# A change to a kernel

A Trainium2 kernel in raw Bass. Each change is traced through the code before it is run; then its result is given, and at the end why.

## The inputs

From the reference program:

~~~python
kernel_name = 'mk_perceiver_d1_seqx_r2_420c5b'
~~~

The reference program's inputs, by name, type and shape:

~~~text
x: float32 [8, 64, 512]
ctx_1024: float32 [8, 1601, 512]
L0_xattn_Wq: float32 [512, 512]
L0_xattn_Wk: float32 [512, 512]
L0_xattn_Wv: float32 [512, 512]
L0_xattn_gru_wih: float32 [1536, 512]
L0_xattn_gru_whh: float32 [1536, 512]
L0_xattn_gru_bih: float32 [1536]
L0_xattn_gru_bhh: float32 [1536]
L0_xattn_slot_norm_w: float32 [512]
L0_xattn_input_norm_w: float32 [512]
L0_attn_Wqkv: float32 [1536, 512]
L0_attn_bqkv: float32 [1536]
L0_attn_Wo: float32 [512, 512]
L0_attn_bo: float32 [512]
L0_ffn_router_w: float32 [512, 8]
L0_ffn_router_b: float32 [8]
L0_ffn_routed_w1: float32 [8, 512, 256]
L0_ffn_routed_w3: float32 [8, 512, 256]
L0_ffn_routed_w2: float32 [8, 256, 512]
L0_ffn_shared_w1: float32 [2, 512, 256]
L0_ffn_shared_w3: float32 [2, 512, 256]
L0_ffn_shared_w2: float32 [2, 256, 512]
~~~

## The kernel

This version passes the check below. Parts that the changes do not touch are left out, as marked.

~~~python
from contextlib import ExitStack
import concourse.bass as bass
from concourse import mybir
F32 = mybir.dt.float32
F16 = mybir.dt.float16
BF16 = mybir.dt.bfloat16
I32 = mybir.dt.int32
ALU = mybir.AluOpType
ACT = mybir.ActivationFunctionType
AX = mybir.AxisListType.X
P = 128
B, K, D, M = 8, 64, 512, 1601
DC = D // P
# ... lines 14 to 17 left out
ITERS = 3
# ... lines 19 to 21 left out
ROWS = B * K
RT = ROWS // P
WS = 128.0
# ... lines 25 to 28 left out
HC = 16
HD = D // HC
# ... lines 31 to 34 left out
NE, NS = 8, 2
HH = 2
# ... lines 37 to 72 left out
def layernorm(dve, st, src, dst, stats, mv, small, ready):
    for t in range(RT):
        n = st(dve.bn_stats(stats[:, t], src[:, t]))
    st.after(n)
    for t in range(RT):
        n = st(dve.bn_aggr(mv[:, t], stats[:, t]))
    st.after(n)
    normalise(dve, st, src, dst, mv, small, ready)
def normalise(dve, st, src, dst, mv, small, ready):
# ... lines 82 to 84 left out
    for t in range(RT):
        dve.tensor_scalar(dst[:, t], src[:, t], mv[:, t, 0:1], rstd[:, t:t + 1], ALU.subtract,
                          ALU.mult).then_inc(ready, 1)
def split_passes(lhs, rhs):
    return [(lhs(0), rhs(0)), (lhs(0), rhs(1)), (lhs(1), rhs(0))]
# ... lines 90 to 101 left out
def recurrence(nc, c, dram, slots, rows, big, e):
    cleared = []
    with ExitStack() as ctx:
# ... lines 105 to 140 left out
        rz = [scratch[:, n, 0:512] for n in range(2)]
        cand = [scratch[:, n, 512:768].rearrange("p (c k) -> p c k", c=DC) for n in range(2)]
        h_squared = cand
        chunk_sum = [scratch[:, n, 768:832] for n in range(2)]
        diff = [scratch[:, n, 0:256].rearrange("p (c k) -> p c k", c=DC) for n in range(2)]
        in_unit1 = unit[1][:].rearrange("p s d -> p (s d)")
        raw_at = [in_unit1.bitcast(F32)[:, j * DC * D:(j + 1) * DC * D].rearrange("p (c d) -> p c d", c=DC) for j in range(3)]
        wqkv_raw = [raw_at[1], raw_at[2], raw_at[0]]
        in_whhT = whhT[:].rearrange("p a c m -> p (a c m)")
        w_qk = in_whhT[:, 0:16 * D].rearrange("p (j i c d) -> p j i c d", j=2, i=2, c=DC)
        wqkv_s = [w_qk[:, 0], w_qk[:, 1], in_unit1[:, 18 * D:].rearrange("p (i c d) -> p i c d", i=2, c=DC)]
        wihT = unit[2][:].rearrange("p s d -> p (s d)")[:, 0:2 * DC * G3].rearrange("p (i c g) -> p i c g", i=2, c=DC)
        wih_raw = words(ctxT[0])[:, 0:GC * D].rearrange("p (g d) -> p g d", g=GC)
        whh_halves = ctxT[1][:].rearrange("p c m -> p (c m)").rearrange("p (s d) -> p s d", d=D)
        f32row = in_whhT[:, 16 * D:20 * D].bitcast(F32).rearrange("p (i d) -> p i d", i=2)
        xr = scratch[:].rearrange("p n w -> p (n w)").rearrange("p (t d) -> p t d", t=RT)
        h0_rows = in_whhT[:, 0:4 * 2 * D].bitcast(F32).rearrange("p (t d) -> p t d", t=RT)
        early = qa[:].rearrange("p n w -> p (n w)").bitcast(F32)
        w_in_row, bias_rows = early[:, 0:D], early[:, D:D + P]
        bias_hi = early[:, D + P:D + P + P // 2].bitcast(F16)
        vec_rows = early[0:2 * DC, D + P + P // 2:D + 2 * P + P // 2]
        w_slot, w_in = vecs[:, 0:DC], vecs[:, DC:2 * DC]
        score = [e.psum[:, 2 * n:2 * n + 2].rearrange("p a b -> p (a b)") for n in range(2)]
# ... lines 164 to 169 stand in the diff
            return score[0][:, 512 * (t % 2):512 * (t % 2) + 512]
        def raw_tile(b, t):
            return tail[:] if t == MT - 1 else unit[b % 3][:, 2 * t + 2:2 * t + 4].rearrange("p s d -> p (s d)").bitcast(F32)
        def high_half(b, t):
            return unit[b % 3][:, hi_at(t)]
        def low_half(b, t):
            return unit[b % 3][:, lo_at(t)]
        def first_of(b):
            return h0_rows[:, b // 2].rearrange("p (c n k) -> p n c k", c=DC, n=2)[:, b % 2] if b < 2 else h_next[:]
        def result(b):
            return slots[:, b // 2, :, b % 2 * K:b % 2 * K + K] if b >= 6 else diff[b % 2]
        wqk_in, wv_in, small_in, bias_in, x_in, whh_in = (sem(n) for n in ("wqk_in", "wv_in", "small_in", "bias_in", "x_in", "whh_in"))
        wih_in = [sem(f"wih_in{g}") for g in range(3)]
        consts_done, picks, zeroed = sem("consts_done"), sem("picks"), sem("zeroed")
        vecs_turned, vecs_out, bias_out = sem("vecs_turned"), sem("vecs_out"), sem("bias_out")
        qkv_hi, qkv_split = sem("qkv_hi"), sem("qkv_split")
        turned, turned_hi, turned_lo = sem("turned"), sem("turned_hi"), sem("turned_lo")
        folded, folded_f32, folded_hi, folded_lo = (sem(n) for n in ("folded", "folded_f32", "folded_hi", "folded_lo"))
        whh_hi, whh_lo = sem("whh_hi"), sem("whh_lo")
        whh_turned = [sem(f"whh_turned{g}") for g in range(2)]
        xn_ready, xT_done, h0_ready = (sem(n) for n in ("xn_ready", "xT_done", "h0_ready"))
        h0_stored = sem("h0_stored")
# ... lines 192 to 241 left out
        def _(sp):
# ... lines 243 to 250 left out
            def turn_context(b):
                n = b % 2
                if b >= 2:
                    sp.wait_ge(scored[n], ITERS * (b // 2))
                for g, (first, end) in enumerate(TURNS):
                    highs, lows = before_half(end)
                    sp.wait_ge(tile_high, b * MT + highs)
                    sp.wait_ge(tile_low, b * MT + lows)
                    sp.dma_start_transpose(ctxT[n][:, DC * first:DC * end], unit[b % 3][:, first:end].rearrange("p s d -> p (s d)"))\
                        .then_inc(tile_turned[n][g], 16)
            sp.dma_start(wqkv_raw[0], dram.Wq.rearrange("(c p) d -> p c d", p=P)).then_inc(wqk_in, 16)
            sp.dma_start(wqkv_raw[1], dram.Wk.rearrange("(c p) d -> p c d", p=P)).then_inc(wqk_in, 16)
            sp.dma_start(w_in_row, dram.input_norm_w.partition_broadcast(P)).then_inc(small_in, 16)
            sp.dma_start(xr, dram.x.rearrange("b k d -> (b k) d").rearrange("(t p) d -> p t d", p=P)).then_inc(x_in, 16)
            sp.dma_start(wqkv_raw[2], dram.Wv.rearrange("(c p) d -> p c d", p=P)).then_inc(wv_in, 16)
            def load_wih(g):
                sp.dma_start(wih_raw[:, DC * g:DC * (g + 1)], dram.gru_wih[g * D:(g + 1) * D, :]
                             .rearrange("(c p) d -> p c d", p=P)).then_inc(wih_in[g], 16)
            load_wih(0)
            sp.wait_ge(zeroed, 2)
            load_context(0)
            load_tail(0)
            load_wih(1)
# ... lines 274 to 280 stand in the diff
            sp.wait_ge(tile_low, MT)
            load_tail(1)
            for g, (first, end, highs, lows) in enumerate(((0, 16, 9, 7), (16, 2 * GC, GC, GC))):
                if g == 0:
                    sp.wait_ge(h0_stored, 16)
                    sp.wait_ge(h_lo[1], 1)
                sp.wait_ge(whh_hi, highs)
                sp.wait_ge(whh_lo, lows)
                sp.dma_start_transpose(whhT[:, first:end].rearrange("p a c m -> p (a c) m"),
                                       whh_halves[:, first:end].rearrange("p s d -> p (s d)")).then_inc(whh_turned[g], 16)
            sp.wait_ge(folded, NF)
            load_context(2)
            for g in range(2):
                sp.wait_ge(whh_turned[g], 16)
            turn_context(1)
            sp.wait_ge(tile_low, 2 * MT)
            load_tail(2)
            for b in range(2, B):
                turn_context(b)
                if b + 1 < B:
                    sp.wait_ge(updated[b % 2], ITERS * (b // 2))
                    load_context(b + 1)
                    sp.wait_ge(tile_low, (b + 1) * MT)
# ... lines 304 to 316 left out
        def _(pool):
            for at, src in ((0, dram.slot_norm_w), (DC, dram.input_norm_w)):
                pool.dma_start(vec_rows[at:at + DC, :], src.rearrange("(c p) -> c p", p=P)).then_inc(vec_in, 16)
# ... lines 320 to 328 left out
            for half in range(2):
                at = 32 * half
                for dst, src in ((0, bih[0:2 * DC]), (2 * DC, bhh[0:2 * DC]), (4 * DC, bhh[2 * DC:GC]), (5 * DC, bih[2 * DC:GC])):
                    pool.dma_start(bias_rows[at + dst:at + dst + src.shape[0], :], src).then_inc(bias_in, 16)
# ... lines 333 to 335 left out
            for part, (first, others) in enumerate(((0, (2 * DC, 32, 32 + 2 * DC)), (4 * DC, (32 + 4 * DC,)))):
                pool.tensor_copy(c.pick[:, part], one_of(first)).then_inc(picks, 1)
                for k, other in enumerate(others):
                    pool.wait_ge(picks, 4 * part + k + 1)
                    pool.tensor_tensor(c.pick[:, part], c.pick[:, part], one_of(other), ALU.add).then_inc(picks, 1)
            st = Steps(pool, pool_done)
            def norms(b):
                pool.wait_ge(rows_seeded, b + 1)
                rsqrt_on(pool, st, ssq[:], rrow[:], rtmp[:], rpoly[:], normed)
            def slot_root(n, step):
                v, y, t, u = (root[n][:, j] for j in range(4))
                pool.wait_ge(seeded[n], step)
                rsqrt_on(pool, st, v, y, t, u, rooted[n])
            norms(0)
            slot_root(0, 1)
            pool.wait_ge(folded, NF)
            pool.dma_start(unit[1][:, 18:HALVES].rearrange("p s d -> p (s d)").bitcast(F32),
                           dram.ctx[1][8 * P:12 * P, :].rearrange("(p t) d -> p (t d)", t=4)).then_inc(late_in, 16)
            slot_root(1, 1)
            norms(1)
            slot_root(0, 2)
            for r in range(1, ROUNDS):
                if r > 1:
                    slot_root(1, r)
                for name in ("w4", "w7"):
                    if name == "w7" and r + 2 < ROUNDS:
                        slot_root(0, r + 2)
                    if norms_in(r, name) is not None:
# ... lines 364 to 375 stand in the diff
            def b_row(f):
                act.wait_ge(folded, f + 1)
                act.activation(fold_dst(f, 0), fold_bank(f), ACT.Copy, scale=w_in[:, f % DC:f % DC + 1]).then_inc(folded_hi, 1)
            def turned_block(t):
                act.wait_ge(turned, t + 1)
                act.activation(wihT[:, 0, :, t * P:(t + 1) * P], turn_bank(t).rearrange("p (c g) -> p c g", c=DC), ACT.Copy,
                               scale=WS).then_inc(turned_hi, 1)
            def x_out(t):
                act.wait_ge(xT_done, t + 1)
                act.copy(h0_rows[:, t], x_bank(t)).then_inc(h0_ready, 1)
            def whh_high(a, b):
                act.wait_ge(whh_in, 16)
                for g in range(a, b):
                    if g >= 2:
                        act.wait_ge(whh_lo, g - 1)
                    act.activation(whh_halves[:, whh_hi_at(g)], whh_raw(g), ACT.Copy, scale=WS).then_inc(whh_hi, 1)
            def squared(b, first, end):
                for t in range(first, end):
                    if t == 0:
                        act.wait_ge(ctx_in[b % 3], 16 * (3 * (b // 3) + 3 - (b % 3 == 1)))
                    if b == 1 and t == 8:
                        act.wait_ge(late_in, 16)
                    if t == MT - 1:
# ... lines 399 to 403 left out
            def high_tiles(b, first, end):
                for t in range(first, end):
# ... lines 406 to 409 left out
                    act.activation(high_half(b, t), raw_tile(b, t), ACT.Copy, scale=rrow[:, t:t + 1]).then_inc(tile_high, 1)
            def slots_out(n, src):
                act.copy(hs[n][:, 0], src).then_inc(h_hi[n], 1)
                act.activation(h_squared[n], src, ACT.Square).then_inc(h_sq[n], 1)
# ... lines 414 to 425 left out
            def exponentials(n, step):
                act.wait_ge(shifted[n], step)
                act.activation(e32[n], e32[n], ACT.Exp, scale=SLOT_SCALE).then_inc(expd[n], 1)
# ... lines 429 to 431 left out
            def gates_out(n, step):
                act.wait_ge(gated[n], step)
                act.activation(rz[n], gate[n][:, 0, :], ACT.Tanh, scale=0.5 / WS).then_inc(rz_tanh[n], 1)
                act.wait_ge(cand_sum[n], step)
                act.activation(cand[n], cand[n], ACT.Tanh, scale=1.0 / WS).then_inc(cand_tanh[n], 1)
# ... lines 437 to 450 left out
            def one_round(r):
# ... lines 452 to 457 left out
                if both:
                    exponentials(0, r + 1)
                    place(r, "w0")
                    attn_high(0, r + 1)
                place(r, "w4")
                if not both:
                    act.wait_ge(updated[0], ITERS * PAIRS)
                    w_high(act, big, e.psum[:, w_bank[0]], wT_half(0, 0), 0)
                exponentials(1, r)
                place(r, "w5")
                attn_high(1, r)
                place(r, "w2")
                if not both:
                    for j in range(1, DC):
                        w_high(act, big, e.psum[:, w_bank[j]], wT_half(j, 0), j)
                if both:
                    gates_out(0, r + 1)
                    slots_on(0, r + 1)
                place(r, "w3")
                place(r, "w7")
                gates_out(1, r)
                slots_on(1, r)
# ... lines 480 to 490 stand in the diff
            squared(0, 0, 4)
            for t in range(4, 8):
                turned_block(t)
                squared(0, t, t + 1)
            for t in range(RT):
                x_out(t)
            first_slots(0)
            first_slots(1)
            for t in range(8, GC):
                turned_block(t)
                squared(0, t, t + 1)
            squared(0, MT - 1, MT)
            act.wait_ge(h0_ready, RT)
            act.dma_start(h0_d.rearrange("p t c n k -> p (t c n k)"), h0_rows.rearrange("p t d -> p (t d)")).then_inc(h0_stored, 16)
            act.wait_ge(vecs_out, 1)
            for i in range(GC):
                b_row(DC + i)
                high_tiles(0, min(2 * i, MT), min(2 * i + 2, MT))
                if i >= GC // 2:
                    whh_high(2 * i - GC, 2 * i - GC + 2)
                    squared(1, i - GC // 2, i - GC // 2 + 1)
                if i == 9:
                    exponentials(0, 1)
            act.wait_ge(h0_stored, 16)
            load_next(2)
            squared(1, 6, 8)
            attn_high(0, 1)
            squared(1, 8, MT)
            high_tiles(1, 0, 10)
            gates_out(0, 1)
            slots_on(0, 1)
            high_tiles(1, 10, MT)
            for r in range(1, ROUNDS):
                one_round(r)
# ... lines 525 to 535 stand in the diff
                                         wihT[:, 0, :, t * P:(t + 1) * P], ALU.mult, ALU.subtract).then_inc(turned_lo, 1)
            def a_row(f):
# ... lines 538 to 545 stand in the diff
                dve.wait_ge(folded_hi, f + 1)
                dve.scalar_tensor_tensor(fold_dst(f, 1), fold_bank(f), w_in[:, f % DC:f % DC + 1], fold_dst(f, 0),
                                         ALU.mult, ALU.subtract).then_inc(folded_lo, 1)
            def whh_low(a, b):
                for g in range(a, b):
                    dve.wait_ge(whh_hi, g + 1)
                    if g == GC - 1:
                        dve.wait_ge(whh_lo, g)
                    dve.scalar_tensor_tensor(whh_halves[:, whh_lo_at(g)], whh_raw(g), WS, whh_halves[:, whh_hi_at(g)],
                                             ALU.mult, ALU.subtract).then_inc(whh_lo, 1)
            def norms(b):
                dve.wait_ge(squares, (b + 1) * MT)
                st.after(st(dve.tensor_scalar(ssq[:], ssq[:], 1.0 / D, RMS_EPS, ALU.mult, ALU.add)))
                root_seed(dve, st, ssq[:], rrow[:], rows_seeded)
            def low_tiles(b, first, end):
                for t in range(first, end):
                    dve.wait_ge(tile_high, b * MT + t + 1)
                    if t == MT - 1:
                        dve.wait_ge(tile_low, b * MT + t)
                    dve.scalar_tensor_tensor(low_half(b, t), raw_tile(b, t), rrow[:, t:t + 1], high_half(b, t),
                                             ALU.mult, ALU.subtract).then_inc(tile_low, 1)
            def slots_low(n, event):
                if event > ITERS * PAIRS:
                    return
                src = h[n] if (event - 1) % ITERS else first_of(2 * ((event - 1) // ITERS) + n)
                dve.wait_ge(h_hi[n], event)
                dve.tensor_tensor(hs[n][:, 1], src, hs[n][:, 0], ALU.subtract).then_inc(h_lo[n], 1)
# ... lines 573 to 577 left out
            def seed(n, step):
                v, y = (root[n][:, j] for j in range(2))
                dve.wait_ge(sq_summed[n], step)
                st.after(st(dve.tensor_scalar(v, score[n][:, 448:512], WS * WS / D, RMS_EPS * WS * WS, ALU.mult, ALU.add)))
                root_seed(dve, st, v, y, seeded[n])
            def q_out(n, step):
# ... lines 584 to 586 left out
                st.after(st(dve.tensor_tensor(q32[n], score[n][:, 512:768].rearrange("p (c k) -> p c k", c=DC),
                                              y.unsqueeze(1).to_broadcast([P, DC, K]), ALU.mult)))
                st.after(st(dve.tensor_copy(qs[n][:, 0], q32[n])))
                dve.tensor_tensor(qs[n][:, 1], q32[n], qs[n][:, 0], ALU.subtract).then_inc(q_split[n], 1)
            def softmax_shift(n, step):
                s = score[n][:, 0:MT * K].rearrange("p (t k) -> p t k", k=K)
# ... lines 593 to 596 left out
                dve.tensor_tensor(e32[n], s, rowmax[n].unsqueeze(2).to_broadcast([P, MT, K]),
                                  ALU.subtract).then_inc(shifted[n], 1)
# ... lines 599 to 609 left out
            def softmax_low(n, step):
                dve.wait_ge(attn_hi[n], step)
                dve.wait_ge(attn_summed[n], step)
                dve.tensor_tensor(attn[n][1], e32[n], attn[n][0], ALU.subtract).then_inc(attn_lo[n], 1)
            def total_out(n, step):
                r = attn_sum[n]
                dve.wait_ge(total_done[n], step)
                st.after(st(dve.tensor_scalar(r, score[n][:, 960:1024], RMS_EPS * AS, None, ALU.add)))
                return st(dve.reciprocal(r, r))
            def update_out(n, step, inverted):
# ... lines 620 to 622 left out
                st.after(st(dve.tensor_tensor(q32[n], score[n][:, 0:256].rearrange("p (c k) -> p c k", c=DC),
                                              r.unsqueeze(1).to_broadcast([P, DC, K]), ALU.mult)))
                st.after(st(dve.tensor_copy(qs[n][:, 0], q32[n])))
                dve.tensor_tensor(qs[n][:, 1], q32[n], qs[n][:, 0], ALU.subtract).then_inc(u_split[n], 1)
# ... lines 627 to 631 left out
            def new_slots(n, step):
# ... lines 633 to 635 left out
                st.after(st(dve.tensor_tensor(diff[n], h[n], cand[n], ALU.subtract)))
# ... lines 637 to 643 left out
            def one_round(r):
# ... lines 645 to 673 left out
                place(r, "w2")
                if both:
                    candidate(0, r + 1)
                inverted = total_out(1, r)
                if not both:
                    for t in range(DONE):
                        norm_tile(dve, rows, rows_n, e, ln_small, t, big.xn_ready)
                    for j in range(DC):
                        w_low(dve, big, e.psum[:, w_bank[j]], wT_half(j, 1), wT_half(j, 0), j)
                if both:
                    new_slots(0, r + 1)
                    slots_low(0, r + 2)
                    chunk_sums(0, r + 2)
                update_out(1, r, inverted)
                if r + 2 < ROUNDS:
                    seed(0, r + 2)
                row_norms(r, "w7")
                place(r, "w3")
                place(r, "w7")
                if r + 2 < ROUNDS:
                    q_out(0, r + 2)
                candidate(1, r)
# ... lines 696 to 721 stand in the diff
            for t in range(4, 8):
                turned_block(t)
            dve.wait_ge(bias_in, 8 * 16)
            st.after(st(dve.tensor_scalar(bias_hi, bias_rows, WS, None, ALU.mult)))
            dve.tensor_copy(c.bias16[:], bias_hi).then_inc(bias_out, 1)
            dve.wait_ge(bias_out, 1)
            dve.scalar_tensor_tensor(c.bias16[32:64, :], bias_rows[32:64, :], WS, bias_hi[32:64, :], ALU.mult,
                                     ALU.subtract).then_inc(bias_out, 1)
            slots_low(0, 1)
            slots_low(1, 1)
            chunk_sums(0, 1)
            chunk_sums(1, 1)
            for t in range(8, GC):
                turned_block(t)
            norms(0)
            seed(0, 1)
            for i in range(GC):
                b_row(DC + i)
                low_tiles(0, min(2 * i, MT), min(2 * i + 2, MT))
                if i == 3:
                    q_out(0, 1)
                if i >= GC // 2:
# ... lines 744 to 755 left out
            slots_low(0, 2)
            chunk_sums(0, 2)
            low_tiles(1, 10, MT)
            seed(0, 2)
            q_out(0, 2)
            for r in range(1, ROUNDS):
                one_round(r)
        @block.tensor
        def _(pe):
            def turn(t):
                if t % DC == 0:
                    pe.wait_ge(wih_in[t // DC], 16)
                if t >= 4:
                    pe.wait_ge(turned_lo, t - 3)
                for dc in range(DC):
                    mm = pe.transpose(turn_bank(t)[:, dc * P:(dc + 1) * P], wih_raw[:, t, dc * P:(dc + 1) * P], c.ident32[:])
                mm.then_inc(turned, 1)
            def fold(f, lhs, rhs):
                if f >= 2:
                    pe.wait_ge(folded_f32 if f - 2 < DC else folded_lo, f - 1)
                n = 0
                for ec in range(DC):
                    for a, b in split_passes(lambda i: lhs(i, ec), lambda i: rhs(i, ec)):
# ... lines 779 to 789 stand in the diff
                pe.wait_ge(xn_ready, t + 1)
                if t >= 2:
                    pe.wait_ge(h0_ready, t - 1)
                for dc in range(DC):
                    mm = pe.transpose(x_bank(t)[:, dc * P:(dc + 1) * P], xr[:, t, dc * P:(dc + 1) * P], c.ident32[:])
                mm.then_inc(xT_done, 1)
            def chunks(dst, weights, operand, start):
                for o in range(len(dst)):
                    for dc in range(DC):
                        for a, b in split_passes(lambda i: weights(i, dc, o), lambda i: operand[:, i, dc]):
                            mm = pe.matmul(dst[o], a, b, start=start, stop=True, skip_group_check=True)
                            start = False
                return mm
            def slot_squares(n, step):
                pe.wait_ge(chunks_summed[n], step)
                pe.matmul(score[n][:, 448:512], c.ones32[:], chunk_sum[n], start=True, stop=True, skip_group_check=True)\
                    .then_inc(sq_summed[n], 1)
            def query(n, step):
                pe.wait_ge(h_hi[n], step)
                pe.wait_ge(h_lo[n], step)
                chunks([score[n][:, 512 + o * K:512 + (o + 1) * K] for o in range(DC)],
                       lambda i, dc, o: A[:, i, dc, o * P:(o + 1) * P], hs[n], True).then_inc(q_done[n], 1)
            def gate_cols(n, g):
# ... lines 813 to 825 left out
            def scores(n, step, first=0, end=MT):
# ... lines 827 to 829 left out
                for t in range(first, end):
# ... lines 831 to 834 left out
                    for dc in range(DC):
                        for a, q in split_passes(lambda i: ctxT[n][:, DC * (lo_at if i else hi_at)(t) + dc], lambda i: qs[n][:, i, dc]):
                            mm = pe.matmul(score[n][:, t * K:(t + 1) * K], a, q, start=(k == 0), stop=(k == 3 * DC - 1),
                                           skip_group_check=True)
                            k += 1
                if end == MT:
                    mm.then_inc(scored[n], 1)
            def update(n, step):
                b = 2 * ((step - 1) // ITERS) + n
                pe.wait_ge(attn_summed[n], step)
                pe.matmul(score[n][:, 960:1024], c.ones32[:], attn_sum[n], start=True, stop=True, skip_group_check=True)\
# ... lines 846 to 849 left out
                for dc in range(DC):
                    for t in range(MT):
                        live = TAIL if t == MT - 1 else P
                        for a, q in split_passes(lambda i: (low_half if i else high_half)(b, t)[0:live, dc * P:(dc + 1) * P],
                                                 lambda i: attn[n][i][0:live, t]):
                            mm = pe.matmul(score[n][:, dc * K:(dc + 1) * K], a, q, start=first, stop=True,
                                           skip_group_check=True)
                            first = False
                mm.then_inc(updated[n], 1)
# ... lines 859 to 879 left out
                    query(1, r)
                hidden_rz(1)
                scores(1, r)
                if both:
                    update(0, r + 1)
                    hidden_n(0)
                hidden_n(1)
                if both:
                    inputs(0, r + 1)
                else:
                    pe.wait_ge(big.x_rows, DONE)
                    for j in range(1, DC):
                        turn_rows(pe, c, e.psum[:, w_bank[j]], wqkv_in_rows[:, j], big.turned)
                update(1, r)
                if r + 2 < ROUNDS:
                    slot_squares(0, r + 2)
                    query(0, r + 2)
                inputs(1, r)
                if not both:
                    pe.wait_ge(big.turned_lo, DC)
                    for t in range(DONE):
                        pe.wait_ge(big.xn_ready, t + 1)
                        turn_rows(pe, c, e.psum[:, x_bank_of[t]], rows_n[:, t], big.x_turned)
# ... lines 903 to 914 stand in the diff
                turn(t)
            slot_squares(0, 1)
            query(0, 1)
            for i in range(GC):
                b_row(DC + i)
                if i == 9:
                    scores(0, 1)
            pe.wait_ge(folded_lo, NF)
            slot_squares(1, 1)
            query(1, 1)
            update(0, 1)
            pe.wait_ge(bias_out, 2)
            pe.wait_ge(picks, 6)
            pe.wait_ge(whh_turned[0], 16)
            biases(0, 0)
            hidden(0, 0, 7)
            pe.wait_ge(whh_turned[1], 16)
            hidden(0, 7, 8)
            hidden_n(0)
            inputs(0, 1)
            slot_squares(0, 2)
            query(0, 2)
            for r in range(1, ROUNDS):
# ... lines 938 to 947 left out
def layernorm_tiles(dve, st, rows, xn, e, small, first, end):
    for t in range(first, end):
        n = st(dve.bn_stats(e.stats[:, t], rows[:, t]))
    st.after(n)
    for t in range(first, end):
        n = st(dve.bn_aggr(e.mv[:, t], e.stats[:, t]))
# ... lines 954 to 957 left out
def norm_tile(dve, rows, xn, e, small, t, ready):
    dve.tensor_scalar(xn[:, t], rows[:, t], e.mv[:, t, 0:1], small[:, 1, t:t + 1], ALU.subtract, ALU.mult).then_inc(ready, 1)
# ... lines 960 to 962 left out
def turn_rows(pe, c, bank, src, done):
    for dc in range(DC):
        mm = pe.transpose(bank[:, dc * P:(dc + 1) * P], src[:, dc * P:(dc + 1) * P], c.ident32[:])
    mm.then_inc(done, 1)
def w_high(act, big, bank, dst, j):
    act.wait_ge(big.turned, j + 1)
    act.activation(dst, bank.rearrange("p (c g) -> p c g", c=DC), ACT.Copy, scale=WS).then_inc(big.turned_hi, 1)
def w_low(dve, big, bank, dst, high, j):
    dve.wait_ge(big.turned_hi, j + 1)
    dve.scalar_tensor_tensor(dst, bank.rearrange("p (c g) -> p c g", c=DC), WS, high, ALU.mult, ALU.subtract).then_inc(big.turned_lo, 1)
# ... lines 973 to 975 left out
def x_low(dve, big, bank, t):
    dve.wait_ge(big.x_hi, t + 1)
    dve.tensor_tensor(big.xT[:, 1, :, t * P:(t + 1) * P], bank.rearrange("p (c r) -> p c r", c=DC),
                      big.xT[:, 0, :, t * P:(t + 1) * P], ALU.subtract).then_inc(big.x_lo, 1)
def side_by_side(src, k):
    return src[:, :, 64 * k:64 * k + 64].rearrange("e c (m r) -> e m c r", r=4)
# ... lines 982 to 985 left out
def head_scores(pe, h, kT, k):
# ... lines 987 to 989 left out
    for g in range(GB):
        for hd in range(2):
            t0 = 64 * k + 8 * g + 4 * hd
            mm = pe.matmul(h.score[64 * hd:64 * hd + 64, k % 2, g * 64:(g + 1) * 64], h.q_heads[:, k % 2, 2 * g + hd, :],
                           kT[:, :, t0:t0 + 4], start=True, stop=True)
    mm.then_inc(h.scored, 1)
def head_shift(dve, h, k):
    s = h.score[:, k % 2, :].rearrange("p (g k) -> p g k", k=64)
# ... lines 998 to 1000 left out
    dve.tensor_tensor(h.e[:, k % 2], s, h.stat[:, k % 2, 0].unsqueeze(2).to_broadcast([P, GB, 64]),
                      ALU.subtract).then_inc(h.shifted, 1)
def project_qkv(nc, c, dram, slots, rows, folded, woT, big, e, h):
    with ExitStack() as ctx:
# ... lines 1005 to 1030 left out
        def fold(eng, j, s, i, ii, landed):
            eng.dma_start(folded[s][:, 4 * i + ii, :], raw[32 * ii:32 * ii + 32, j, :]).then_inc(landed, 16)
        block = ctx.enter_context(nc.Block())
        @block.sync
        def _(sp):
# ... lines 1036 to 1040 left out
            for j in range(NJ):
                s, i = divmod(j, HG)
                sp.wait_ge(proj_out, j + 1)
                for ii in range(4 if s < 2 else 2):
                    fold(sp, j, s, i, ii, moved if s < 2 else big.v_moved)
            sp.wait_ge(e.zeroed, 16)
        @block.gpsimd
        def _(pool):
            pool.memset(nothing, 0.0).then_inc(cleared, 1)
            for j in range(2 * HG, NJ):
                pool.wait_ge(proj_out, j + 1)
                for ii in range(2, 4):
                    fold(pool, j, 2, j - 2 * HG, ii, big.v_too)
        @block.scalar
        def _(act):
# ... lines 1056 to 1064 left out
            for j in range(NJ):
                act.wait_ge(projected, j + 1)
                act.activation(raw[:, j, :], bank[:, j % 4, :], ACT.Identity, bias=bias[:, j:j + 1],
                               scale=1.0 / WS).then_inc(proj_out, 1)
# ... lines 1069 to 1072 left out
                if j >= NJ - 2:
                    act.wait_ge(moved, 8 * HG * 16)
                    q_block(act, h, folded[0], j - NJ + 2)
# ... lines 1076 to 1098 left out
        def _(pe):
# ... lines 1100 to 1115 left out
            for j in range(NJ):
# ... lines 1117 to 1120 left out
                for dc in range(DC):
                    for a, b in split_passes(lambda i: wT[:, i, dc, j * P:(j + 1) * P], lambda i: xT[:, i, dc, :]):
                        mm = pe.matmul(bank[:, j % 4, :], a, b, start=(n == 0), stop=(n == 3 * DC - 1))
                        n += 1
                mm.then_inc(projected, 1)
# ... lines 1126 to 1128 left out
            for k in range(2):
                head_scores(pe, h, folded[1], k)
# ... lines 1131 to 1133 left out
def turn_tile(pe, c, e, bank, t):
    pe.wait_ge(e.x_ready, t + 1)
    for dc in range(DC):
        mm = pe.transpose(bank[:, dc * P:(dc + 1) * P], e.xn[:, t, dc], c.ident32[:])
    mm.then_inc(e.x_turned, 1)
# ... lines 1139 to 1141 left out
def tile_low(dve, e, bank, t):
    dve.wait_ge(e.x_hi, t + 1)
    dve.tensor_tensor(tile_halves(e, t)[:, 1], bank.rearrange("p (c r) -> p c r", c=DC), tile_halves(e, t)[:, 0],
                      ALU.subtract).then_inc(e.x_lo, 1)
def router_products(pe, e, t):
# ... lines 1147 to 1152 left out
    for dc in range(DC):
        mm = pe.matmul(e.route[:, at:at + NE], tile_halves(e, t)[:, 1, dc], e.rw16[:, dc, 0],
                       start=False, stop=True, skip_group_check=True)
    return mm
def head_attention(nc, c, dram, slots, rows, folded, woT, big, e_all, h):
    qT, kT, vT = folded
    with ExitStack() as ctx:
# ... lines 1160 to 1203 left out
        def _(pool):
            pool.memset(prob, 0.0).then_inc(zeroed, 1)
            st = Steps(pool, pool_done)
            for t in range(RT - 1):
# ... lines 1208 to 1211 left out
                pool.tensor_scalar(e_all.xn[:, t], rows[:, t].rearrange("p (c r) -> p c r", c=DC), e_all.mv[:, t, 0:1],
                                   rstd[:, one], ALU.subtract, ALU.mult).then_inc(e_all.x_ready, 1)
        @block.scalar
        def _(act):
# ... lines 1216 to 1234 left out
            def exponentials(k):
                act.wait_ge(shifted, k + 1)
                ek = e[:, k % 2].rearrange("p g k -> p (g k)")
                act.activation(ek, ek, ACT.Exp, scale=HEAD_SCALE).then_inc(expd, 1)
# ... lines 1239 to 1266 left out
        def _(dve):
# ... lines 1268 to 1292 left out
            def vals_low(t):
                dve.wait_ge(vals_hi, t + 1)
                dve.tensor_tensor(valsS[:, 1, :, t * P:(t + 1) * P], valsT[:, :, t * P:(t + 1) * P],
                                  valsS[:, 0, :, t * P:(t + 1) * P], ALU.subtract).then_inc(vals_lo, 1)
            def add_y(t):
                dve.wait_ge(y_done, t + 1)
                dve.wait_ge(bo_added, RT)
                dve.scalar_tensor_tensor(rows[:, t], yb[:], 1.0 / WS, rows[:, t], ALU.mult, ALU.add).then_inc(y_out, 1)
                dve.wait_ge(y_out, t + 1)
                st.after(st(dve.bn_stats(e_all.stats[:, t], rows[:, t])))
                st.after(st(dve.bn_aggr(e_all.mv[:, t], e_all.stats[:, t])))
# ... lines 1304 to 1307 left out
            for k in range(B):
# ... lines 1309 to 1313 left out
                if k == 4:
                    dve.wait_ge(e_all.r_in, 32)
                    dve.tensor_scalar(e_all.rw16[:, :, 0], e_all.rw[:], WS, None, ALU.mult).then_inc(e_all.rw_hi, 1)
                    dve.wait_ge(e_all.rw_hi, 1)
                    dve.scalar_tensor_tensor(e_all.rw16[:, :, 1], e_all.rw[:], WS, e_all.rw16[:, :, 0], ALU.mult, ALU.subtract)\
# ... lines 1319 to 1337 left out
        def _(pe):
            def turn_v(k):
# ... lines 1340 to 1342 left out
                for g in range(GB):
                    mm = pe.transpose(vb[:, g * HD:(g + 1) * HD], v_heads[:, k % 2, g, :], c.ident32[0:HD, 0:HD])
                mm.then_inc(v_turned, 1)
            def turn_probs(k):
                pe.wait_ge(prob_out, 2 * (k + 1))
                for j in range(2):
                    if k >= 1:
                        pe.wait_ge(pT_out, 2 * (k - 1) + j + 1)
                    for g in range(4):
                        mm = pe.transpose(probT[:, j, g * P:(g + 1) * P], prob[:, k % 2, 4 * j + g, :], c.ident32[:])
                    mm.then_inc(prob_turned, 1)
            def values(k):
                pe.wait_ge(v_out, k + 1)
                for j in range(2):
# ... lines 1357 to 1359 left out
                    for g in range(4):
                        mm = pe.matmul(value[0:HD, j, g * P:(g + 1) * P], v[:, k % 2, 4 * j + g, :],
                                       pT[:, k % 2, 4 * j + g, :], start=True, stop=True)
                    mm.then_inc(valued, 1)
            def project(t):
# ... lines 1365 to 1368 left out
                for dc in range(DC):
                    for a, b in split_passes(lambda i: valsS[:, i, dc, t * P:(t + 1) * P], lambda i: woT[:, i, dc, :]):
                        mm = pe.matmul(yb[:], a, b, start=(n == 0), stop=(n == 3 * DC - 1))
                        n += 1
                mm.then_inc(y_done, 1)
# ... lines 1374 to 1416 left out
def shared_high(act, e, n):
# ... lines 1418 to 1422 left out
    act.activation(high, raw, ACT.Copy, scale=WS).then_inc(e.shared_hi, 1)
def shared_low(dve, e, n):
    dve.wait_ge(e.shared_hi, n + 1)
    raw, high, low = shared_chunk(e, n)
    dve.scalar_tensor_tensor(low, raw, WS, high, ALU.mult, ALU.subtract).then_inc(e.shared_lo, 1)
def wall_high(act, e, first, end):
    for i in range(first, end):
# ... lines 1430 to 1435 left out
        act.activation(high, raw, ACT.Copy, scale=WS).then_inc(e.wall_hi, 1)
def wall_low(dve, e, first, end):
    for i in range(first, end):
        dve.wait_ge(e.wall_hi, i + 1)
        raw, high, low = routed_chunk(e, piece_at(i))
        dve.scalar_tensor_tensor(low, raw, WS, high, ALU.mult, ALU.subtract).then_inc(e.wall_lo, 1)
def raw_of(wall, n):
    return wall[:, 2 * CHUNKS * n + 3:2 * CHUNKS * (n + 1) + 3].rearrange("p s d -> p (s d)").bitcast(F32)
def experts(nc, c, dram, rows, out, e):
    with ExitStack() as ctx:
# ... lines 1446 to 1450 left out
        wall, wall_in = e.wall, e.wall_in
# ... lines 1452 to 1490 left out
        FIRST = NSB - LATE
# ... lines 1492 to 1543 left out
        def _(act):
            def tanh_of(b):
# ... lines 1546 to 1548 left out
                act.activation(th[:, b % 2], hid[:, b % 2, 0:HH * P], ACT.Tanh, scale=0.5 / WS).then_inc(tanhd, 1)
# ... lines 1550 to 1554 left out
            def y_out(k):
# ... lines 1556 to 1558 left out
                act.activation(ysb[:, k % RT], yb[:, k % RT], ACT.Copy, scale=1.0 / (WS * GS)).then_inc(y_copied, 1)
# ... lines 1560 to 1581 left out
        def _(dve):
            st = Steps(dve, dve_done)
            def gated(b):
# ... lines 1585 to 1589 left out
                dve.scalar_tensor_tensor(g32[:, b % 2], t, 0.5 * GS / (WS * WS), hid[:, b % 2, HH * P:2 * HH * P], ALU.mult, ALU.mult)\
                    .then_inc(g_done, 1)
            def turned_low(b):
                dve.wait_ge(gs_hi, b + 1)
                dve.tensor_tensor(gs[:, b % 2, 1], gTb[:, 0:HH * P].rearrange("p (h r) -> p h r", h=HH), gs[:, b % 2, 0], ALU.subtract)\
                    .then_inc(gs_lo, 1)
            def shared_sum(t, b):
                dve.wait_ge(down_done, b + 1)
                dve.scalar_tensor_tensor(rows[:, t], yb[:, t], 1.0 / (WS * GS), rows[:, t], ALU.mult, ALU.add).then_inc(shared_out, 1)
# ... lines 1599 to 1607 left out
            def choose():
# ... lines 1609 to 1611 left out
                st.after(st(dve.scalar_tensor_tensor(lg, logits[:, :, 0], 1.0 / WS, rb_row[:].unsqueeze(1).to_broadcast([P, RT, NE]),
                                                     ALU.mult, ALU.add)))
                st.after(st(dve.scalar_tensor_tensor(lg, logits[:, :, 1], 1.0 / WS, lg, ALU.mult, ALU.add)))
# ... lines 1615 to 1618 left out
                dve.tensor_tensor(col[:, 2], col[:, 1], col[:, 0], ALU.subtract).then_inc(gexp_in, 1)
# ... lines 1620 to 1624 left out
            def find_places():
# ... lines 1626 to 1635 left out
                for step, (src, dst) in enumerate(((0, 1), (1, 0), (0, 1))):
                    st.after(st(dve.tensor_tensor(right(sums[dst], 0), right(sums[src], 0), right(sums[src], 1 << step), ALU.add)))
# ... lines 1638 to 1648 left out
            def rows_low(t):
                dve.wait_ge(x16_hi, t + 1)
                dve.tensor_tensor(x16[:, t, 1].rearrange("p (c r) -> p c r", c=DC), e.xn[:, t],
                                  x16[:, t, 0].rearrange("p (c r) -> p c r", c=DC), ALU.subtract).then_inc(x16_lo, 1)
            var, rstd, tmp = (e.root[:, j, LAST:] for j in range(3))
            rsqrt(dve, st, var, rstd, tmp)
            dve.tensor_scalar(e.xn[:, LAST], rows[:, LAST].rearrange("p (c r) -> p c r", c=DC), e.mv[:, LAST, 0:1], rstd,
                              ALU.subtract, ALU.mult).then_inc(e.x_ready, 1)
# ... lines 1657 to 1680 left out
        def _(pe):
# ... lines 1682 to 1687 left out
            def up(b):
# ... lines 1689 to 1699 left out
                for dc in range(DC):
# ... lines 1701 to 1704 left out
                    for a, w in split_passes(x_half, w_half):
                        mm = pe.matmul(hid[:, b % 2], a, w, start=(n == 0), stop=(n == 3 * DC - 1))
                        n += 1
                mm.then_inc(hid_done, 1)
            def turn(b):
# ... lines 1710 to 1712 left out
                for h in range(HH):
                    mm = pe.transpose(gTb[:, h * P:(h + 1) * P], g32[:, b % 2, h * P:(h + 1) * P], c.ident32[:])
                mm.then_inc(g_turned, 1)
            def down(b):
# ... lines 1717 to 1719 left out
                if 0 <= k < RT:
                    pe.wait_ge(shared_out, 1 + max(i for i, d in enumerate(drained) if d[1] == k and RT * d[0] + k < FIRST))
# ... lines 1722 to 1726 left out
                for h in range(HH):
                    def w_half(i):
                        return shared_half(s, i, DC + h) if k < 0 else wall_half(owner_of[k], i, DC + h)
                    for a, w in split_passes(lambda i: gs[:, b % 2, i, h], w_half):
                        mm = pe.matmul(yb[:, t if k < 0 else k % RT], a, w, start=(n == 0 and (s == 0 or k >= 0 or RT + t >= FIRST)), stop=(n == 3 * HH - 1),
                                       skip_group_check=True)
                        n += 1
                mm.then_inc(down_done, 1)
            for b in range(NALL + 2):
# ... lines 1736 to 1740 left out
                if b == 1:
# ... lines 1742 to 1748 left out
                    for t in range(RT):
                        mm = pe.matmul(route[:, at + RT * NE:at + (RT + 1) * NE], c.ones32[:], both[:, t], start=False, stop=True,
                                       skip_group_check=True)
                    mm.then_inc(counted, 1)
# ... lines 1753 to 1760 left out
def perceiver_kernel(nc, x, ctx_1024, Wq, Wk, Wv, gru_wih, gru_whh, gru_bih, gru_bhh, slot_norm_w, input_norm_w,
# ... lines 1762 to 1770 left out
    with ExitStack() as ctx:
# ... lines 1772 to 1786 left out
        e.wall = sb("wall", [P, 2 * CHUNKS * NE + 3, D], F16)
        e.psum = ctx.enter_context(nc.psum_tensor("banks", [P, 8, 512], F32))
# ... lines 1789 to 1801 left out
        e.stats = sb("e_stats", [P, RT, 6], F32)
# ... lines 1803 to 1817 left out
        folded = [heads[at:at + HD, 0:HC * ROWS].rearrange("p (c t) -> p c t", c=HC) for at in (HD, 0, 2 * HD)]
# ... lines 1819 to 1821 left out
        h.score = e.psum[:, 0:2]
        h.stat = sb("t_stat", [P, 2, 2, GB], F32)
        h.q_ready, h.scored, h.largest, h.shifted = (sem("t_" + n) for n in ("q_ready", "scored", "largest", "shifted"))
        project_qkv(nc, c, dram, slots, rows, folded, e.woT, big, e, h)
        head_attention(nc, c, dram, slots, rows, folded, e.woT, big, e, h)
# ... lines 1827 to 1832 left out
def kernel(**inputs):
# ... lines 1834 to 1843 left out
    for i, (shape, dtype) in enumerate(_OUTS):
# ... lines 1845 to 1850 left out
~~~

## The check

Each version is built for the chip and then run in the instruction-level simulator with its race detector on. The run must end, and the outputs must be finite and agree with the reference within bounds. A version can fail by a data race, a semaphore race, a deadlock, NaN or inf, wrong values, a read of memory that it has not written, or a refusal by the build. The simulator fills memory that was never written with NaN and refuses most reads of bytes that still belong to an earlier tile.

## Change 1, to the kernel above

~~~diff
--- before.py
+++ after.py
@@ -164,6 +164,8 @@
         gate = [e.psum[:, 4 + 2 * n:6 + 2 * n] for n in range(2)]
         def fold_bank(f):
             return score[1][:, 512 * (f % 2):512 * (f % 2) + 512]
+        def a_bank(f):
+            return score[1 - f // 2][:, 512 * (f % 2):512 * (f % 2) + 512]
         def turn_bank(t):
             return gate[1 - t % 4 // 2][:, t % 2, :]
         def x_bank(t):
@@ -274,7 +276,7 @@
             load_wih(2)
             sp.dma_start(whh_halves[:, 2:2 * GC + 2].rearrange("p s d -> p (s d)").bitcast(F32).rearrange("p (c d) -> p c d", c=GC),
                          dram.gru_whh.rearrange("(c p) d -> p c d", p=P)).then_inc(whh_in, 16)
-            sp.wait_ge(qkv_split, 3)
+            sp.wait_ge(qkv_split, 2 * DC + 1)
             load_context(1, (0, 1))
             sp.wait_ge(turned, GC)
             turn_context(0)
@@ -364,12 +366,8 @@
                         norms(norms_in(r, name))
         @block.scalar
         def _(act):
-            def raw_high(j):
-                if j == 0:
-                    act.wait_ge(wqk_in, 32)
-                if j == 2:
-                    act.wait_ge(wv_in, 16)
-                act.activation(wqkv_s[j][:, 0], wqkv_raw[j], ACT.Copy, scale=WS).then_inc(qkv_hi, 1)
+            def raw_high(j, ec):
+                act.activation(wqkv_s[j][:, 0, ec], wqkv_raw[j][:, ec], ACT.Copy, scale=WS).then_inc(qkv_hi, 1)
             def a_row(f):
                 act.wait_ge(folded_f32, f + 1)
                 act.copy(fold_dst(f, 0), f32row[:, f % 2]).then_inc(folded_hi, 1)
@@ -480,11 +478,14 @@
                 if not both:
                     for t in range(DONE):
                         x_high(act, big, e.psum[:, x_bank_of[t]], t)
-            raw_high(0)
-            raw_high(1)
-            a_row(0)
-            raw_high(2)
-            for f in range(1, DC):
+            act.wait_ge(wqk_in, 32)
+            for ec in range(DC):
+                for j in range(2):
+                    raw_high(j, ec)
+            act.wait_ge(wv_in, 16)
+            act.wait_ge(qkv_split, 2 * DC)
+            act.activation(wqkv_s[2][:, 0], wqkv_raw[2], ACT.Copy, scale=WS).then_inc(qkv_hi, 1)
+            for f in range(DC):
                 a_row(f)
             for t in range(4):
                 turned_block(t)
@@ -525,11 +526,10 @@
         @block.vector
         def _(dve):
             st = Steps(dve, dve_done)
-            def split_raw(j):
-                src = wqkv_raw[j].rearrange("p c d -> p (c d)")
-                hi, lo = (wqkv_s[j][:, n].rearrange("p c d -> p (c d)") for n in range(2))
-                dve.wait_ge(qkv_hi, j + 1)
-                dve.scalar_tensor_tensor(lo, src, WS, hi, ALU.mult, ALU.subtract).then_inc(qkv_split, 1)
+            def split_raw(j, ec):
+                dve.wait_ge(qkv_hi, 2 * ec + j + 1)
+                dve.scalar_tensor_tensor(wqkv_s[j][:, 1, ec], wqkv_raw[j][:, ec], WS, wqkv_s[j][:, 0, ec], ALU.mult, ALU.subtract)\
+                    .then_inc(qkv_split, 1)
             def turned_block(t):
                 dve.wait_ge(turned_hi, t + 1)
                 dve.scalar_tensor_tensor(wihT[:, 1, :, t * P:(t + 1) * P], turn_bank(t).rearrange("p (c g) -> p c g", c=DC), WS,
@@ -538,8 +538,10 @@
                 dve.wait_ge(folded, f + 1)
                 if f >= 2:
                     dve.wait_ge(folded_hi, f - 1)
-                dve.scalar_tensor_tensor(f32row[:, f % 2], fold_bank(f), w_slot[:, f:f + 1], w_in_row,
+                    dve.wait_ge(folded_lo, f - 1)
+                dve.scalar_tensor_tensor(f32row[:, f % 2], a_bank(f), w_slot[:, f:f + 1], w_in_row,
                                          ALU.mult, ALU.mult).then_inc(folded_f32, 1)
+            def a_low(f):
                 dve.wait_ge(folded_hi, f + 1)
                 dve.tensor_tensor(fold_dst(f, 1), f32row[:, f % 2], fold_dst(f, 0), ALU.subtract).then_inc(folded_lo, 1)
             def b_row(f):
@@ -696,26 +698,30 @@
                 new_slots(1, r)
                 slots_low(1, r + 1)
                 chunk_sums(1, r + 1)
-            split_raw(0)
-            split_raw(1)
+            for ec in range(DC):
+                for j in range(2):
+                    split_raw(j, ec)
             dve.wait_ge(vecs_turned, 1)
             dve.tensor_scalar(vecs[:], gate[1][:, 1, 0:2 * DC], 1.0 / WS, None, ALU.mult).then_inc(vecs_out, 1)
+            dve.wait_ge(qkv_hi, 2 * DC + 1)
+            dve.scalar_tensor_tensor(wqkv_s[2][:, 1], wqkv_raw[2], WS, wqkv_s[2][:, 0], ALU.mult, ALU.subtract).then_inc(qkv_split, 1)
             dve.wait_ge(vecs_out, 1)
             dve.wait_ge(small_in, 16)
             a_row(0)
-            split_raw(2)
+            a_row(1)
+            a_low(0)
+            a_row(2)
+            a_low(1)
+            a_row(3)
+            a_low(2)
+            a_low(3)
             dve.wait_ge(x_in, 16)
-            for t in range(2):
-                st(dve.bn_stats(e.stats[:, t], xr[:, t]))
-            a_row(1)
-            for t in range(2, RT):
+            for t in range(RT):
                 n = st(dve.bn_stats(e.stats[:, t], xr[:, t]))
             st.after(n)
             for t in range(RT):
                 n = st(dve.bn_aggr(e.mv[:, t], e.stats[:, t]))
             st.after(n)
-            a_row(2)
-            a_row(3)
             for t in range(4):
                 turned_block(t)
             normalise(dve, st, xr, xr, e.mv, ln_small, xn_ready)
@@ -779,11 +785,18 @@
                         mm = pe.matmul(fold_bank(f), a, b, start=(n == 0), stop=(n == 3 * DC - 1))
                         n += 1
                 mm.then_inc(folded, 1)
-            def a_row(f):
-                fold(f, lambda i, ec: wqkv_s[0][:, i, ec, f * P:(f + 1) * P], lambda i, ec: wqkv_s[1][:, i, ec, :])
+            def a_rows():
+                for ec in range(DC):
+                    pe.wait_ge(qkv_split, 2 * (ec + 1))
+                    for f in range(DC):
+                        passes = split_passes(lambda i: wqkv_s[0][:, i, ec, f * P:(f + 1) * P], lambda i: wqkv_s[1][:, i, ec, :])
+                        for m, (a, b) in enumerate(passes):
+                            mm = pe.matmul(a_bank(f), a, b, start=(ec == 0 and m == 0), stop=(ec == DC - 1 and m == 2))
+                        if ec == DC - 1:
+                            mm.then_inc(folded, 1)
             def b_row(f):
                 g, dc = divmod(f - DC, DC)
-                pe.wait_ge(qkv_split, 3)
+                pe.wait_ge(qkv_split, 2 * DC + 1)
                 pe.wait_ge(turned_lo, DC * (g + 1))
                 fold(f, lambda i, ec: wqkv_s[2][:, i, ec, dc * P:(dc + 1) * P], lambda i, ec: wihT[:, i, ec, g * D:(g + 1) * D])
             def x_turned(t):
@@ -903,12 +916,11 @@
             pe.wait_ge(consts_done, 3)
             pe.wait_ge(vec_in, 32)
             pe.transpose(gate[1][:, 1, 0:2 * DC], vec_rows, c.ident32[0:2 * DC, 0:2 * DC]).then_inc(vecs_turned, 1)
-            pe.wait_ge(qkv_split, 2)
-            for f in range(DC):
-                a_row(f)
+            a_rows()
             pe.wait_ge(vecs_out, 1)
             for t in range(8):
                 turn(t)
+            pe.wait_ge(folded_f32, DC)
             for t in range(RT):
                 x_turned(t)
             for t in range(8, GC):
~~~

### Trace

1. The hunks in order:
- `a_bank(f)` is new: f=0,1 give `score[1]` (banks 2, 3), and f=2,3 give `score[0]` (banks 0, 1).
- SP's wait before `load_context(1, (0, 1))` goes from `qkv_split` 3 to 2*DC+1 = 9.
- ACT `raw_high(j, ec)` handles one [P, 512] chunk and loses its inner waits.
- ACT start: `wqk_in` 32, eight chunks, `wv_in`, `qkv_split` 8, Wv in one instruction, then `a_row` 0..3.
- DVE `split_raw(j, ec)` is chunked; `a_row` reads `a_bank` and gains a `folded_lo` wait; `a_low` is split off.
- DVE start is reordered, with all A rows before the `bn_stats`.
- PE `a_rows` runs ec outermost over four banks; `b_row` waits for 9; `folded_f32` DC is waited for before `x_turned`.

2. Increment counts. ACT raises `qkv_hi` in the order (ec0,j0), (ec0,j1), ..., (ec3,j1), which gives 1..8, then Wv gives 9. DVE waits `2 * ec + j + 1`: first 1, then 2, middle (2,0) 5, last (3,1) 8. Each matches its chunk. `qkv_split` rises 1..8, and Wv makes it 9. PE waits `2 * (ec + 1)`: 2, 4, 6, 8, so Wq and Wk chunk ec are both split. The high halves are covered as well, since each split waited for its `qkv_hi`.

3. Does the Wv split overwrite raw Wk? `raw_at[j]` covers 8D fp16 columns each: 0:8D, 8D:16D, 16D:24D. `wqkv_raw[1]` is `raw_at[2]`, 16D:24D. `wqkv_s[2]` starts at 18D: high at 18D:22D, low at 22D:26D. So the high write lands on raw Wk. ACT's `act.wait_ge(qkv_split, 2 * DC)` stands in front of it, and value 8 means that DVE has read every Wk chunk, each after ACT had read it. The low write waits `qkv_hi` 9, which follows that same point. Raw Wv lies at 0:8D and neither write touches it.

4. Does SP's context load into `unit[1]` come too early? It waits for 9, so the last reader of any raw weight, the DVE Wv split, is complete. ACT's reads precede it through `qkv_hi`. PE reads only `wqkv_s`; A's halves live in `in_whhT`, and Wv's lie from 18D on. The Pool load of the range from slot 18 still waits `folded` NF.

5. PE accumulation. For each f, `start` is true at ec=0, m=0 and `stop` at ec=3, m=2, which makes 12 matmuls per bank. Could an interleaved start clear another group's bits? The Trainium skill's page on PSUM confines a clear to the 2 KiB bank of the output; the four groups occupy banks 2, 3, 0, 1, one whole bank each. `folded` is raised four times, at ec=3, in f order. `split_passes` builds its list at once, so the lambdas see the current ec and f.

6. Bank collisions. While DVE reads bank 2 for f=0, PE writes banks 3, 0, 1, then goes on to `turn`, which uses the gate banks 4..7. The vecs transpose sits in bank 7 (`gate[1][:, 1]`), and PE waits `vecs_out` before `turn(0)`. `x_turned` uses `score[0]`, banks 0 and 1, which now hold rows 2 and 3. `pe.wait_ge(folded_f32, DC)` requires all four DVE reads first, and the semaphore's increment is on the reading instruction itself.

7. First `b_row`, f=4: `fold` waits `folded_f32` f-1 = 3 and writes `fold_bank(4)`, bank 2, whose previous contents were row 0. f=5 waits 4 and writes bank 3, formerly row 1. f=6 waits `folded_lo` 5, the completed low part of f=4. Those old formulas fit the new bank map. `slot_squares(0, 1)` and `query(0, 1)` in banks 0 and 1 come after x rows, and so after row 3 was read.

8. The `f32row` double buffer. DVE order: row0, row1, low0, row2, low1, row3, low2, low3.
- row2 overwrites buffer 0: it waits `folded_hi` 1 (ACT's copy of row 0) and `folded_lo` 1 (low0's read).
- row3 waits 2 and 2, after low1.
- low2 waits `folded_hi` 3; ACT's copy 2 waits `folded_f32` 3.
- low3 waits 4.

A low reads `f32row` written on the same engine. `folded_hi` f+1 follows ACT's copy, which followed `folded_f32` f+1, so that read-after-write is covered by completion.

9. Other overlaps. `f32row` is 16D:20D of `whhT`; the split Wq and Wk are 0:16D, disjoint. `h0_rows` is 0:8D, on the split Wq, and is written by ACT after `xT_done`, which PE raises after `a_rows`. DVE's reads of those high halves came before `qkv_split` 8. The bytes of A itself are declared in lines left out; rows are written no earlier than their `folded`, and `w_in_row` is still read from `qa`, unchanged.

10. Is A complete for `query(0, 1)`? It waits `h_lo` 1, raised by `slots_low(0, 1)` on DVE. `a_low(3)` now stands earlier in that same queue, before the `st.after` waits of the statistics. The skill's page on PSUM calls the VectorE queue strict FIFO. ACT's copies precede through `folded_hi` 4.

11. Can the engines block each other? ACT's wait for `qkv_split` 8 needs only DVE's eight splits, which need only ACT's eight earlier chunks. DVE then waits `vecs_turned`; PE issues that transpose before `a_rows`. DVE's `qkv_hi` 9 needs `wv_in` and value 8, both on the way. `a_row(0)` needs `folded` 1, and PE's `a_rows` depends on `qkv_split` 8 alone. ACT's `a_row(3)` needs DVE row3, which needs `folded_hi` 2 and `folded_lo` 2, both earlier. PE `turn(4)` waits `turned_lo` 1, and DVE's `turned_block(0)` follows the A rows and the statistics, which wait only `x_in`. PE's `folded_f32` 4 is met before `turned_lo` can be. No cycle appears.

12. Removed lines and shapes. `wqk_in` 32 and `wv_in` 16 reappear before their first readers. `x_in` still precedes all four `bn_stats`; `st.after(n)` waits on the last of each group. Chunk operands are [P, 512] on both sides. Wv's DVE split takes [P, 4, 512] views with equal shapes, start partition 0 on every input. `a_rows` output width is 512 fp32 columns, exactly one bank. Left-out lines that might wait on `qkv_split` cannot be judged.

13. Weighing. The riskiest accesses are the x transposes over banks 0 and 1, closed by `pe.wait_ge(folded_f32, DC)`, and the Wv write over raw Wk, closed by `act.wait_ge(qkv_split, 2 * DC)`. The sums have the same terms per row. No fault was found, so the forecast is that the version passes.

Verdict before the run: it passes the check (chance of passing: 91 in 100).

### Result

The version passed the check. It also gave the right result on a Trainium2 chip.

## Why change 1 passed

A near version failed with a data race:

~~~text
RaceCondition: Single-core race (core 0)
WRITE(wall) without proper synchronization with prior op READ(wall) which is DVE instruction #4, but this WRITE is only synchronized with DVE instructions through #0.
Prior Instruction I-1744 : DVE TensorScalarPtr wait:S[qkv_hi]>=4 out=[dt.float16@whhT_set+6656:[[12288, 128], [1, 512]]] in=[dt.float32@wall_set+11264:[[25344, 128], [1, 512]], 128, dt.float16@whhT_set+4608:[[12288, 128], [1, 512]]] op0=AluOpType.mult reverse0=False op1=AluOpType.subtract reverse1=False apply_transpose=False is_tensor_scalar_addr=False is_scalar_tensor_tensor=True is_tensor_tensor_scan=False negate_second_output=False  update:S[qkv_split]++1
[cut]
~~~

From that version to this one:

~~~diff
--- before.py
+++ after.py
@@ -484,4 +484,5 @@
                     raw_high(j, ec)
             act.wait_ge(wv_in, 16)
+            act.wait_ge(qkv_split, 2 * DC)
             act.activation(wqkv_s[2][:, 0], wqkv_raw[2], ACT.Copy, scale=WS).then_inc(qkv_hi, 1)
             for f in range(DC):
~~~

The easiest place to break was ACT's single Wv high write over raw Wk. `in_unit1[:, 18 * D:]` puts the Wv high halves at columns 18D:22D, while raw Wk, `raw_at[2]`, fills 16D:24D. Wk chunks 1 and 2 therefore lie under that write. In this version `act.wait_ge(qkv_split, 2 * DC)` holds it until all eight DVE splits have completed.

The near version lacks only that line. Its message names DVE instruction #4, waiting for `qkv_hi` 4: split (ec=1, j=1), the first Wk chunk inside the written range. Its output at `whhT_set+6656` is column 13D, the low half of Wk chunk 1, and its high operand at 4608 is 9D. The racing WRITE(wall) is synchronized with DVE only "through #0". The message prints no second instruction, so the ACT Wv activation is the likely writer, being the one the missing wait stood before.

Neither ACT's own `qkv_hi` increments nor `wv_in` says that DVE has read raw Wk. The deciding rule comes from the message and agrees with the Trainium skill's overview: engines run in parallel and only semaphores order them. The low write is safe too, as DVE waits `qkv_hi` 9, raised after that point.

The trace in hindsight. The decisive step was 3: it placed the Wv high write at 18D:22D on raw Wk at 16D:24D and closed it with `act.wait_ge(qkv_split, 2 * DC)`, the very line whose absence raced. Steps 5 to 8 recount correctly: banks 2, 3, 0, 1, and waits of 3, 4 and 5 for f=4, 5, 6.



Step 9 left the bytes of `fold_dst` open, and step 12 any unseen waits; the pass settles these for the simulator, and the correct chip result agrees. Step 10 leaned on strict FIFO for the completion of `a_low(3)` before `h_lo` is raised; no wait on `folded_lo` 4 is printed before the query, and none is needed here, since `h_lo` is raised on completion of a later DVE compute instruction.

To carry over. When a staging buffer's raw data is split in chunks by two engines and later overwritten by one of them, check that the overwriting engine waits for the other engine's last read; its own increments do not show that.
